# A change to a kernel

A Trainium2 kernel in raw Bass. Each change is traced through the code before it is run; then its result is given, and at the end why.

## The inputs

From the reference program:

~~~python
kernel_name = 'mk_flamingo_gated_d1_seqx_r8_4f330a'
~~~

The reference program's inputs, by name, type and shape:

~~~text
x: float32 [4, 256, 256]
ctx_1024: float32 [4, 64, 128]
mask_BxS2_bf1: bool [4, 64]
g_xattn: float32 [1]
g_ffn: float32 [1]
L0_xattn_Wq: float32 [256, 2048]
L0_xattn_Wk: float32 [128, 1024]
L0_xattn_Wv: float32 [128, 1024]
L0_xattn_Wo: float32 [2048, 256]
L0_ffn_gate_w: float32 [4, 256]
L0_ffn_w1: float32 [4, 512, 256]
L0_ffn_w3: float32 [4, 512, 256]
L0_ffn_w2: float32 [4, 256, 512]
L0_ffn_sw1: float32 [256, 256]
L0_ffn_sw3: float32 [256, 256]
L0_ffn_sw2: float32 [256, 256]
~~~

## The kernel

This version passes the check below. Parts that the changes do not touch are left out, as marked.

~~~python
import math
from contextlib import ExitStack
import concourse.bass as bass
from concourse import mybir
F32 = mybir.dt.float32
F32R = mybir.dt.float32r
BF16 = mybir.dt.bfloat16
I32 = mybir.dt.int32
U32 = mybir.dt.uint32
U8 = mybir.dt.uint8
ALU = mybir.AluOpType
ACT = mybir.ActivationFunctionType
AX = mybir.AxisListType
P = 128
NB, T, D = 4, 256, 256
S, DV = 64, 128
NH, NG, HD = 16, 8, 128
KD = D // P
NT = NB * T // P
TPB = T // P
NE, H, HS = 4, 512, 256
JE, JS = H // P, HS // P
NM = JS + NE * JE
SW = NH * S
KVQ = 2 * HD + 2 * D
UPC = 2 * KD * P
FFC = UPC + D
REG = 2 * SW * KD
NBLK = 2 * NT + NE - 1
NJ = NT
NCOL = NE * NJ + NE - 1
RS = 4
SCALE = float(HD) ** -0.5
EPS = 1e-5
MASKED = 1e30
HALVES = [(0, 4), (4, 8)]
GROUPS = [(0, 4), (4, 8)]
FIRST = (2 * 4 * P - NE * (P - 1) + P - 1) // P
def wait(eng, sem, n):
    if isinstance(n, int) and n <= 0:
        return
    eng.wait_ge(sem, n)
def build(nc, x, ctxT_kv0, mask, gates, kvq, wo, gwT, ffn, ident_c, before_c, out):
    with ExitStack() as ctx:
        def sb(name, shape, dt=F32):
            return ctx.enter_context(nc.sbuf_tensor(name, shape, dt))
        def sem(name):
            return ctx.enter_context(nc.semaphore(name))
        reg = sb("reg", [P, 2 * NB * REG], F32R)
        reg_at = nc.sbuf_base - 2 * NB * REG * 4
        def over(name, at, shape, dt):
            return nc.alloc_sbuf_tensor_at(name, shape, dt, offset=reg_at + at * 4)
        x_sb = sb("x_sb", [P, NT * D])
        xT_hi = sb("xT_hi", [P, KD, NT * P], F32R)
        xT_lo = sb("xT_lo", [P, KD, NT * P], F32R)
        PT_hi = sb("PT_hi", [P, NG, P], F32R)
        PT_lo = sb("PT_lo", [P, NG, P], F32R)
        w_hi = sb("w_hi", [P, JS, FFC], F32R)
        w_lo = sb("w_lo", [P, JS, FFC], F32R)
# ... lines 60 to 64 left out
        before = sb("before", [P, NE * NE])
# ... lines 66 to 72 left out
        tg = sb("tg", [P, 2])
# ... lines 74 to 139 left out
        WE = JE * FFC
# ... lines 141 to 144 left out
        sT = [over("sT_first", SP3, [P, 2, JS, 4 * P], F32R), over("sT_rest", SP2 + 2048, [P, 2, JS, 4 * P], F32R)]
# ... lines 146 to 152 left out
        s_hid = hid_f
# ... lines 154 to 157 left out
        VT = probs[:, 1, 0:2 * NB * S].rearrange("p (s n) -> p s n", s=2)
# ... lines 159 to 164 left out
        x2d = nc.dram_tensor("x2d", (NT * P, D), F32, kind="Internal").ap()
        bankP, bankQ, bankR, bankS = [ctx.enter_context(nc.psum_tensor(f"bank{c}", [P, 2, 512], F32)) for c in "PQRS"]
        scores_ps = [bankP, bankQ]
        up_ps = [bankP, bankQ]
        su_ps = [(bankP[:, 0, :], bankP[:, 1, :]), (bankQ[:, 0, :], bankR[:, 0, :])]
        turn_ps = bankS[:, 0, :]
        y_acc = bankS[:, 1, 0:D]
        sd_ps = [bankQ[:, 1, 0:D], y_acc]
        x2t_ps = [bankS[:, int(n == NT - 2), 0:D] for n in range(NT)]
        pv_acc = [{NT - 3: bankP[:, 0, 0:D], NT - 2: bankP[:, 1, 0:D]}.get(n, y_acc) for n in range(NT)]
        route_ps = [bankQ[:, 1, :], bankR[:, 1, :]]
# ... lines 176 to 198 left out
        pv_ps, x1_ok, st2, mv2_ok = sem("pv_ps"), sem("x1_ok"), sem("st2"), sem("mv2_ok")
# ... lines 200 to 206 left out
        lists, route, spot_ok, sel_ok, comb_ok, wpart = sem("lists"), sem("route"), sem("spot_ok"), sem("sel_ok"), sem("comb_ok"), sem("wpart")
        selw_ok, tok_ps, wgt_ps, settled, list_ok = sem("selw_ok"), sem("tok_ps"), sem("wgt_ps"), sem("settled"), sem("list_ok")
        tokt_ok, wgt_ok, tok_ok = sem("tokt_ok"), sem("wgt_ok"), sem("tok_ok")
        s_up, s_silu, s_gate, s_hi, s_lo, s_dn = [sem(n) for n in ("s_up", "s_silu", "s_gate", "s_hi", "s_lo", "s_dn")]
        xf_ok, base_st = sem("xf_ok"), sem("base_st")
        gx_ld = [sem(f"gx_ld{i}") for i in range(4)]
        g_ps, g_hi, g_lo = sem("g_ps"), sem("g_hi"), sem("g_lo")
        u_ps, h_silu, h_gate, h_ps, h_hi, h_lo, y_ps, y_ok, y_add = [sem(n) for n in (
            "u_ps", "h_silu", "h_gate", "h_ps", "h_hi", "h_lo", "y_ps", "y_ok", "y_add")]
        def split3(eng, acc, l_hi, l_lo, r_hi, r_lo, start, stop, **kw):
            eng.matmul(acc, l_hi, r_hi, start=start, stop=False, **kw)
            eng.matmul(acc, l_hi, r_lo, start=False, stop=False, **kw)
            return eng.matmul(acc, l_lo, r_hi, start=False, stop=stop, **kw)
        def by_head(ap):
            return ap.rearrange("p (h s) -> p h s", s=S)
        def xtile(n):
            return x_sb[:, bass.ds(n * D, D)]
        def cols(n):
            return slice(n * P, (n + 1) * P)
        block = ctx.enter_context(nc.Block())
        @block.sync
        def _(sp):
# ... lines 229 to 235 left out
            def load_ffn(m):
                if m >= RS:
                    sp.wait_ge(wf_lo, m - RS + 1)
                s = (m + 2) % RS
                sp.dma_start(raw[:, s, :], ffn[m]).then_inc(ffn_ld[s], 16)
            def store_x2(n):
                sp.wait_ge(xn2_ok, n + 1)
                sp.dma_start(x2d[cols(n), :], xn2[:, n % 2, :]).then_inc(x2_st[n % 2], 16)
# ... lines 244 to 275 left out
                load_ffn(2 * n + 7)
            store_x2(6)
            store_x2(7)
            for n in range(NT):
                sp.wait_ge(xf_ok, n + 1)
                sp.dma_start(out[cols(n), :], xtile(n)).then_inc(base_st, 16)
            sp.wait_ge(base_st, 16 * NT)
            sp.wait_ge(y_add, 16 * NBLK)
        @block.tensor
        def _(pe):
            def keys_values(g, s, n):
                if isinstance(g, int) and g == 0:
# ... lines 288 to 356 left out
            def attend(n, q):
                if q == 0:
                    wait(pe, x1_ok, n if n < NT - 3 else NT - 3 if n == NT - 1 else 0)
                    if n == NT - 3:
                        pe.wait_ge(sub_ok, NT - 1)
                pe.wait_ge(pt_lo, n * 2 + q + 1)
                for g in range(q * NG // 2, (q + 1) * NG // 2):
                    mm = split3(pe, pv_acc[n], PT_hi[:, g, :], PT_lo[:, g, :], VO_hi[:, n // TPB, g, :], VO_lo[:, n // TPB, g, :],
                                g == 0, g == NG - 1)
                if q == 1:
                    mm.then_inc(pv_ps, 1)
# ... lines 368 to 374 left out
            def turn_x2(n):
                pe.wait_ge(xn2_ok, n + 1)
                if n == NT - 2:
                    pe.wait_ge(x1_ok, NT)
                else:
                    wait(pe, lg_rd, min(n, NT - 2))
                for k in range(KD):
                    mm = pe.transpose(x2t_ps[n][:, k * P:(k + 1) * P], xn2[:, n % 2, k * P:(k + 1) * P], ident[:, :])
                mm.then_inc(x2_ps, 1)
            def gate_logits(n):
                pe.wait_ge(x2_lo, n + 1)
                for k in range(KD):
                    for i, half in enumerate((xT_hi, xT_lo)):
                        mm = pe.matmul(x2t_ps[n][:, 0:2 * NE], half[:, k, cols(n)], gw[:, k, :], start=k + i == 0, stop=k + i == KD)
                mm.then_inc(lg_ps, 1)
            def shared_up(u, mat):
                hf, j = divmod(u, JS)
                t = slice(hf * 4 * P, (hf + 1) * 4 * P)
                pe.wait_ge(x2_lo, 4 * hf + 4)
                wait(pe, s_gate, u - 1)
                for k in range(KD):
                    c = slice((mat * KD + k) * P, (mat * KD + k + 1) * P)
                    mm = split3(pe, su_ps[j][mat], w_hi[:, j, c], w_lo[:, j, c], xT_hi[:, k, t], xT_lo[:, k, t], k == 0, k == KD - 1)
                mm.then_inc(s_up, 1)
            def shared_down(n):
                hf = n // 4
                pe.wait_ge(s_lo, JS * (hf + 1))
                wait(pe, xf_ok, n - 1)
                if n == 0:
                    pe.wait_ge(settled, 1)
                if n == 1:
                    pe.wait_ge(lg_rd, NT - 1)
                for j in range(JS):
                    mm = split3(pe, sd_ps[n % 2], sT[hf][:, 0, j, cols(n % 4)], sT[hf][:, 1, j, cols(n % 4)],
                                w_hi[:, j, UPC:FFC], w_lo[:, j, UPC:FFC], j == 0, j == JS - 1)
                mm.then_inc(s_dn, 1)
            def places(h):
                t0, t1 = GROUPS[h]
                pe.wait_ge(keep_ok, h + 1)
# ... lines 414 to 426 left out
            def token_table(h):
                pe.wait_ge(sel_ok, h + 1)
                if h == 0:
                    pe.wait_ge(pt_lo, 2 * NT)
                else:
                    pe.wait_ge(wgt_ok, 1)
                for t in range(GROUPS[h][1]):
                    for e in range(NE):
                        mm = pe.matmul(tab_ps[:, e, 0:2, :], spot[:, t * NE + e, :], sel[:, t * NE + e, :, :],
                                       start=t + e == 0, stop=t == GROUPS[h][1] - 1, skip_group_check=True)
                mm.then_inc(tok_ps, 1)
            def weight_table(h):
                pe.wait_ge(selw_ok, h + 1)
                if h == 0:
                    pe.wait_ge(settled, 2)
                else:
                    pe.wait_ge(tokt_ok, 2)
                for t in range(GROUPS[h][1]):
                    for e in range(NE):
                        mm = pe.matmul(tab_ps[:, e, 2:5, :], spot[:, t * NE + e, :], selw[:, t * NE + e, :, :],
                                       start=t + e == 0, stop=t == GROUPS[h][1] - 1, skip_group_check=True)
                mm.then_inc(wgt_ps, 1)
            def turn_block(i):
                pe.wait_ge(gx_ld[i % 4], 16 * (i // 4 + 1))
                if i == 0:
                    pe.wait_ge(lg_rd, NT)
                wait(pe, g_lo, i)
                for k in range(KD):
                    mm = pe.transpose(turn_ps[:, k * P:(k + 1) * P], x_blk[:, i % 4, k * P:(k + 1) * P], ident[:, :])
                mm.then_inc(g_ps, 1)
            def expert_of(i):
                if i in (0, FIRST):
                    pe.wait_ge(list_ok, 1 if i == 0 else 2)
                return pe.value_load(exp_of[0:1, i:i + 1], min_val=0, max_val=NE - 1)
            def up_block(i, e, between):
                pe.wait_ge(g_lo, i + 1)
                wait(pe, h_gate, i - 1)
                if i == 0:
                    pe.wait_ge(s_gate, 2 * JS)
                hi = e_hi[:, bass.ds(e, 1), :].rearrange("p a (j c) -> p (a j) c", c=FFC)
                lo = e_lo[:, bass.ds(e, 1), :].rearrange("p a (j c) -> p (a j) c", c=FFC)
                for mat in range(2):
# ... lines 469 to 475 left out
            def turn_hidden(i):
                pe.wait_ge(h_gate, i + 1)
                wait(pe, h_lo, i)
                for j in range(JE):
                    mm = pe.transpose(hid_ps[:, j * P:(j + 1) * P], hid_f[:, i % 2, j * P:(j + 1) * P], ident[:, :])
                mm.then_inc(h_ps, 1)
            def down_block(i, e):
                pe.wait_ge(h_lo, i + 1)
                wait(pe, y_ok, i)
                hi = e_hi[:, bass.ds(e, 1), :].rearrange("p a (j c) -> p (a j) c", c=FFC)
                lo = e_lo[:, bass.ds(e, 1), :].rearrange("p a (j c) -> p (a j) c", c=FFC)
                for j in range(JE):
                    o = slice(j * P, (j + 1) * P)
                    mm = split3(pe, y_acc, hT_hi[:, i % 2, o], hT_lo[:, i % 2, o], hi[:, j, UPC:FFC], lo[:, j, UPC:FFC],
                                j == 0, j == JE - 1)
                mm.then_inc(y_ps, 1)
# ... lines 492 to 534 left out
            attend(6, 1)
            turn_p(7, 1)
            gate_logits(4)
            attend(7, 0)
            turn_x2(5)
            attend(7, 1)
            pe.wait_ge(wf_lo, JS)
            pe.wait_ge(x1_ok, NT - 1)
            shared_up(0, 0)
            places(0)
            shared_up(0, 1)
            gate_logits(5)
            turn_x2(6)
            pe.wait_ge(pt_lo, 2 * NT)
            shared_up(1, 0)
            turn_x2(7)
            shared_up(1, 1)
            gate_logits(6)
            shared_up(2, 0)
            shared_up(2, 1)
            gate_logits(7)
            shared_down(0)
            shared_down(1)
            token_table(0)
            shared_up(3, 0)
            shared_up(3, 1)
            shared_down(2)
            shared_down(3)
            e = [expert_of(0)]
            shared_down(4)
            shared_down(5)
            shared_down(6)
            turn_block(0)
            shared_down(7)
            pe.wait_ge(wf_lo, NM)
            for i in range(NBLK):
                if i + 1 < NBLK:
                    turn_block(i + 1)
                if i == 1:
                    pe.wait_ge(xf_ok, NT)
                if i == 2:
                    token_table(1)
                up_block(i, e[i], lambda: turn_hidden(i - 1) if i > 0 else None)
                if i == 0:
# ... lines 579 to 582 left out
                    weight_table(0)
                if i > 0:
                    down_block(i - 1, e[i - 1])
                if i == 5:
                    weight_table(1)
            turn_hidden(NBLK - 1)
            down_block(NBLK - 1, e[NBLK - 1])
        @block.scalar
        def _(act):
            def split_wq(g, s, n):
                act.wait_ge(kvq_ld[s], (n + 1) * 16)
                wait(act, a_ps, (g - 1) * 2)
                act.copy(w_hi[:, s, 0:2 * D], raw_kvq[:, s, 2 * HD:KVQ]).then_inc(wq_hi, 1)
            def split_k(g, s):
                act.wait_ge(kv_ps, g + 1)
                act.copy(KT_hi[:, s, :], bankP[:, s, 0:NB * S]).then_inc(k_hi, 1)
# ... lines 599 to 630 left out
            def split_p(n, q):
                act.wait_ge(pt_ps, n * 2 + q + 1)
                act.copy(PT_hi[:, q * NG // 2:(q + 1) * NG // 2, :],
                         bankR[:, q, :].rearrange("p (g n) -> p g n", n=P)).then_inc(pt_hi, 1)
            def normal_x2(n):
                act.wait_ge(mrneg2_ok, n + 1)
                if n >= 2:
                    act.wait_ge(x2_ps, n - 1)
                    act.wait_ge(x2_st[n % 2], 16 * (n // 2))
                act.activation(xn2[:, n % 2, :], xtile(n), ACT.Identity, bias=mrneg2[:, n:n + 1], scale=rstd2[:, n:n + 1]).then_inc(xn2_ok, 1)
            def split_x2(n):
                act.wait_ge(x2_ps, n + 1)
                act.copy(xT_hi[:, :, cols(n)], x2t_ps[n].rearrange("p (k n) -> p k n", k=KD)).then_inc(x2_hi, 1)
            def split_w(m):
                s = (m + 2) % RS
                act.wait_ge(ffn_ld[s], (m // RS + 1) * 16)
                if m < JS:
                    act.wait_ge(a_ps, 2 * NG)
                    to = w_hi[:, m, :]
                else:
                    e, j = divmod(m - JS, JE)
                    act.wait_ge(*((sc_ps, 2 * TPB + e * TPB) if e < NE - 1 else (pv_ps, 2 * TPB)))
                    if e == NE - 2:
                        act.wait_ge(pv_ps, TPB)
                    to = e_hi[:, e, j * FFC:(j + 1) * FFC]
                act.copy(to, raw[:, s, :]).then_inc(wf_hi, 1)
            def raise_e(h):
                t0, t1 = GROUPS[h]
                act.wait_ge(lsub_ok, h + 1)
                act.activation(lexp[:, t0:t1, :], lsub[:, t0:t1, :], ACT.Exp).then_inc(lexp_ok, 1)
            def shared_silu(u):
                act.wait_ge(s_up, 2 * u + 1)
                if u == 0:
                    act.wait_ge(pv_ps, NT)
                wait(act, s_lo, u - 1)
                act.activation(s_hid[:, u % 2, :], su_ps[u % JS][0], ACT.Silu).then_inc(s_silu, 1)
            def shared_split(u):
                act.wait_ge(s_gate, u + 1)
                act.copy(sT[u // JS][:, 0, u % JS, :], s_hid[:, u % 2, :]).then_inc(s_hi, 1)
            def split_block(i):
                act.wait_ge(g_ps, i + 1)
                wait(act, u_ps, 2 * (i - 1))
                act.copy(gT_hi[:, i % 2, :], turn_ps[:, 0:D]).then_inc(g_hi, 1)
            def silu_block(i):
                act.wait_ge(u_ps, 2 * i + 1)
                if i == 0:
                    act.wait_ge(s_lo, 2 * JS)
                wait(act, h_ps, i - 1)
                act.activation(hid_f[:, i % 2, :], up_ps[i % 2][:, 0, :], ACT.Silu).then_inc(h_silu, 1)
            def split_hidden(i):
                act.wait_ge(h_ps, i + 1)
                if i == 0:
                    act.wait_ge(s_dn, NT)
                wait(act, y_ps, i - 1)
                act.copy(hT_hi[:, i % 2, :], hid_ps).then_inc(h_hi, 1)
            def tokens_of(i):
                if i in (0, FIRST):
                    act.wait_ge(list_ok, 1 if i == 0 else 2)
                    act.wait_ge(tokt_ok, 1 if i == 0 else 2)
                c = act.value_load(col[0:1, i:i + 1], min_val=0, max_val=(NE * NJ if i < FIRST else NCOL) - 1)
                act.copy(tok[:, i:i + 1], tok_tab[:, bass.ds(c, 1)]).then_inc(tok_ok, 1)
                return c
            def out_block(i, c):
                act.wait_ge(y_ps, i + 1)
                if i in (0, FIRST):
                    act.wait_ge(wgt_ok, 1 if i == 0 else 2)
                wait(act, y_add, 16 * (i - 3))
                act.activation(y_blk[:, i % 4, :], y_acc, ACT.Copy,
                               scale=(wgt_first if i < FIRST else wgt_tab)[:, bass.ds(c, 1)]).then_inc(y_ok, 1)
# ... lines 700 to 763 left out
            split_x2(5)
            raise_e(0)
            act.activation(warm[:, :], mhalf[:, 0:1], ACT.Silu)
            normal_x2(6)
            shared_silu(0)
            split_w(15)
            split_w(16)
            normal_x2(7)
            split_x2(6)
            shared_split(0)
            split_x2(7)
            shared_silu(1)
            split_w(17)
            shared_split(1)
            shared_silu(2)
            c = [tokens_of(0)]
            shared_split(2)
            shared_silu(3)
            c.append(tokens_of(1))
            shared_split(3)
            for i in range(2, FIRST - 1):
                c.append(tokens_of(i))
            raise_e(1)
            split_block(0)
            c.append(tokens_of(FIRST - 1))
            for i in range(NBLK):
                if i + 1 < NBLK:
                    split_block(i + 1)
                if i > 0:
                    split_hidden(i - 1)
                if i == 0:
                    act.activation(warm[:, :], mhalf[:, 0:1], ACT.Silu)
                if i > 1 and i + FIRST - 1 - (i == 2) < NBLK:
                    c.append(tokens_of(i + FIRST - 1 - (i == 2)))
                silu_block(i)
                if i > 0:
                    out_block(i - 1, c[i - 1])
                if i == 2:
                    c.append(tokens_of(FIRST + 1))
            split_hidden(NBLK - 1)
            out_block(NBLK - 1, c[NBLK - 1])
        @block.vector
        def _(dve):
            def split_kv(g, s):
                dve.wait_ge(k_hi, g + 1)
                dve.tensor_tensor(KT_lo[:, s, :], bankP[:, s, 0:NB * S], KT_hi[:, s, :].bitcast(F32), ALU.subtract)
                wait(dve, vo_ps, (g - 1) * 2)
                dve.tensor_copy(VT[:, s, :], bankP[:, s, NB * S:]).then_inc(kv_sb, 1)
            def evict_query_side(g):
# ... lines 813 to 872 left out
            def split_p(n, q):
                dve.wait_ge(pt_hi, n * 2 + q + 1)
                o = slice(q * NG // 2, (q + 1) * NG // 2)
                dve.tensor_tensor(PT_lo[:, o, :], bankR[:, q, :].rearrange("p (g n) -> p g n", n=P),
                                  PT_hi[:, o, :].bitcast(F32), ALU.subtract).then_inc(pt_lo, 1)
            def add_attention(n):
                dve.wait_ge(pv_ps, n + 1)
                b = n // TPB
                dve.scalar_tensor_tensor(xtile(n), pv_acc[n], tga[:, b:b + 1], xtile(n), ALU.mult, ALU.add).then_inc(x1_ok, 1)
            def statistics(n):
                dve.wait_ge(x1_ok, n + 1)
                dve.bn_stats(stats2[:, n * 6:n * 6 + 6], xtile(n)).then_inc(st2, 1)
            def aggregate(n):
                dve.wait_ge(st2, n + 1)
                dve.bn_aggr(mv2[:, n * 2:n * 2 + 2], stats2[:, n * 6:n * 6 + 6]).then_inc(mv2_ok, 1)
            def split_x2(n):
                dve.wait_ge(x2_hi, n + 1)
                dve.tensor_tensor(xT_lo[:, :, cols(n)], x2t_ps[n].rearrange("p (k n) -> p k n", k=KD),
                                  xT_hi[:, :, cols(n)].bitcast(F32), ALU.subtract).then_inc(x2_lo, 1)
            def read_logits(n):
                dve.wait_ge(lg_ps, n + 1)
                dve.tensor_reduce(logits[:, n, :], x2t_ps[n][:, 0:2 * NE].rearrange("p (i e) -> p e i", i=2), AX.X, ALU.add).then_inc(lg_rd, 1)
            def shared_gate(u):
                dve.wait_ge(s_silu, u + 1)
                dve.wait_ge(s_up, 2 * u + 2)
                dve.tensor_tensor(s_hid[:, u % 2, :], su_ps[u % JS][1], s_hid[:, u % 2, :], ALU.mult).then_inc(s_gate, 1)
            def shared_split(u):
                dve.wait_ge(s_hi, u + 1)
                dve.tensor_tensor(sT[u // JS][:, 1, u % JS, :], s_hid[:, u % 2, :],
                                  sT[u // JS][:, 0, u % JS, :].bitcast(F32), ALU.subtract).then_inc(s_lo, 1)
            def add_shared(n):
                dve.wait_ge(s_dn, n + 1)
                dve.scalar_tensor_tensor(xtile(n), sd_ps[n % 2], tg[:, 1:2], xtile(n), ALU.mult, ALU.add).then_inc(xf_ok, 1)
            def below_largest(h):
                t0, t1 = GROUPS[h]
                lg = logits[:, t0:t1, :]
                dve.wait_ge(lg_rd, t1)
                dve.tensor_reduce(lmax[:, t0:t1], lg, AX.X, ALU.max).then_inc(largest, 1)
                dve.wait_ge(largest, h + 1)
                dve.tensor_tensor(lsub[:, t0:t1, :], lg, lmax[:, t0:t1].unsqueeze(2).to_broadcast([P, t1 - t0, NE]),
                                  ALU.subtract).then_inc(lsub_ok, 1)
            def choose(h):
# ... lines 915 to 930 left out
                dve.wait_ge(route, k + 4)
                dve.tensor_reduce(rank[:, t0:t1, :], pairs(gt), AX.X, ALU.add).then_inc(route, 1)
                dve.wait_ge(route, k + 5)
                dve.tensor_scalar(keep16[:, t0:t1, :], rank[:, t0:t1, :], 2.0, None, ALU.is_lt).then_inc(keep_ok, 1)
                dve.tensor_scalar(rest[:, t0:t1, :], rank[:, t0:t1, :], 2.0, None, ALU.is_ge).then_inc(wpart, 1)
                dve.tensor_scalar(keep[:, t0:t1, :], rank[:, t0:t1, :], 2.0, tg[:, 1:2], ALU.is_lt, ALU.mult).then_inc(wpart, 1)
                dve.wait_ge(wpart, h * 8 + 1)
                dve.tensor_tensor(rest[:, t0:t1, :], rest[:, t0:t1, :], from_end[:, t0:t1].unsqueeze(2).to_broadcast([P, nt, NE]),
                                  ALU.mult).then_inc(wpart, 1)
            def settle(h):
                t0, t1 = GROUPS[h]
                a, z = t0 * NE, t1 * NE
                k = h * 9 + 5
                dve.wait_ge(place_done, h + 1)
                dve.wait_ge(wpart, h * 8 + 3)
                dve.tensor_tensor(place[:, a:z].rearrange("p (t e) -> p t e", e=NE), place_ps[h][:, t0:t1, :], rest[:, t0:t1, :],
                                  ALU.add).then_inc(route, 1)
                dve.tensor_scalar(count_i[:, :], count_ps[h], float(h * (P - 1)), None, ALU.add).then_inc(settled, 1)
                dve.wait_ge(route, k + 1)
                dve.tensor_scalar(slot[:, a:z], place[:, a:z], P - 1, None, ALU.bitwise_and).then_inc(route, 1)
                dve.tensor_scalar(blk[:, a:z], place[:, a:z], 7, None, ALU.logical_shift_right).then_inc(route, 1)
            def spots(h, t0, t1):
                a, z = t0 * NE, t1 * NE
                dve.wait_ge(route, h * 9 + 8)
                dve.tensor_tensor(spot[:, a:z, :], iota_j[:, :].unsqueeze(1).to_broadcast([P, z - a, P]),
                                  slot[:, a:z].unsqueeze(2).to_broadcast([P, z - a, P]), ALU.is_equal).then_inc(spot_ok, 1)
            def select(h):
                a, z = GROUPS[h][0] * NE, GROUPS[h][1] * NE
                n = z - a
                dve.tensor_tensor(hit[:, a:z, :], iota_j[:, 0:NJ].unsqueeze(1).to_broadcast([P, n, NJ]),
                                  blk[:, a:z].unsqueeze(2).to_broadcast([P, n, NJ]), ALU.is_equal).then_inc(route, 1)
                dve.wait_ge(route, h * 9 + 9)
                dve.wait_ge(spot_ok, 2 * h + 2)
                dve.tensor_tensor(sel[:, a:z, :, :], hit[:, a:z, :].unsqueeze(2).to_broadcast([P, n, 2, NJ]),
                                  val[:, a:z, 0:2].unsqueeze(3).to_broadcast([P, n, 2, NJ]), ALU.mult).then_inc(sel_ok, 1)
            def weigh(h):
                t0, t1 = GROUPS[h]
                a, z = t0 * NE, t1 * NE
                n, k = z - a, h * 8 + 3
                dve.wait_ge(lexp_ok, h + 1)
                dve.tensor_reduce(lsum[:, t0:t1], lexp[:, t0:t1, :], AX.X, ALU.add).then_inc(wpart, 1)
                dve.wait_ge(wpart, k + 1)
                dve.reciprocal(lrcp[:, t0:t1], lsum[:, t0:t1]).then_inc(wpart, 1)
                dve.wait_ge(wpart, k + 2)
                dve.tensor_tensor(lexp[:, t0:t1, :], lexp[:, t0:t1, :], lrcp[:, t0:t1].unsqueeze(2).to_broadcast([P, t1 - t0, NE]),
                                  ALU.mult).then_inc(wpart, 1)
# ... lines 977 to 1029 left out
            def read_tokens(h):
                dve.wait_ge(tok_ps, h + 1)
                with nc.allow_low_precision("small whole numbers"):
                    dve.tensor_reduce(tok_tab[:, 0:NE * NJ].rearrange("p (e j) -> p e j", e=NE),
                                      tab_ps[:, :, 0:2, :].rearrange("p e v j -> p e j v"), AX.X, ALU.add).then_inc(tokt_ok, 1)
                dve.wait_ge(tokt_ok, h + 1)
            def read_weights(h):
                dve.wait_ge(wgt_ps, h + 1)
                dve.tensor_reduce((wgt_first, wgt_tab)[h][:, 0:NE * NJ].rearrange("p (e j) -> p e j", e=NE),
                                  tab_ps[:, :, 2:5, :].rearrange("p e v j -> p e j v"), AX.X, ALU.add).then_inc(wgt_ok, 1)
            def split_block(i):
                dve.wait_ge(g_hi, i + 1)
                dve.tensor_tensor(gT_lo[:, i % 2, :], turn_ps[:, 0:D], gT_hi[:, i % 2, :].bitcast(F32), ALU.subtract).then_inc(g_lo, 1)
            def gate_block(i):
                dve.wait_ge(h_silu, i + 1)
                dve.wait_ge(u_ps, 2 * i + 2)
                dve.tensor_tensor(hid_f[:, i % 2, :], up_ps[i % 2][:, 1, :], hid_f[:, i % 2, :], ALU.mult).then_inc(h_gate, 1)
            def split_hidden(i):
                dve.wait_ge(h_hi, i + 1)
                dve.tensor_tensor(hT_lo[:, i % 2, :], hid_ps, hT_hi[:, i % 2, :].bitcast(F32), ALU.subtract).then_inc(h_lo, 1)
# ... lines 1050 to 1131 left out
            split_p(6, 1)
            statistics(5)
            aggregate(5)
            split_p(7, 0)
            split_x2(4)
            add_attention(6)
            statistics(6)
            split_p(7, 1)
            aggregate(6)
            read_logits(4)
            below_largest(0)
            choose(0)
            split_x2(5)
            add_attention(7)
            statistics(7)
            aggregate(7)
            settle(0)
            spots(0, 0, 2)
            read_logits(5)
            shared_gate(0)
            split_x2(6)
            spots(0, 2, 4)
            split_x2(7)
            shared_gate(1)
            shared_split(0)
            read_logits(6)
            shared_split(1)
            select(0)
            list_first()
            shared_gate(2)
            read_logits(7)
            read_tokens(0)
            add_shared(0)
            shared_split(2)
            add_shared(1)
            below_largest(1)
            shared_gate(3)
            add_shared(2)
            shared_split(3)
            add_shared(3)
            add_shared(4)
            weigh(0)
            add_shared(5)
            split_block(0)
            add_shared(6)
            add_shared(7)
            choose(1)
            for i in range(NBLK):
                if i + 1 < NBLK:
                    split_block(i + 1)
                if i == 2:
                    read_tokens(1)
                if i > 0:
                    split_hidden(i - 1)
                gate_block(i)
                if i == 0:
                    settle(1)
                    spots(1, 4, 6)
                    spots(1, 6, 8)
                if i == 1:
                    read_weights(0)
                    select(1)
                    list_rest()
                if i == 4:
                    weigh(1)
                if i == 5:
                    read_weights(1)
            split_hidden(NBLK - 1)
        @block.gpsimd
        def _(pool):
            def split_wq(g, s):
                pool.wait_ge(wq_hi, g + 1)
                pool.tensor_tensor(w_lo[:, s, 0:2 * D], raw_kvq[:, s, 2 * HD:KVQ], w_hi[:, s, 0:2 * D].bitcast(F32),
                                   ALU.subtract).then_inc(wq_lo, 1)
            def finish_x(h):
                t0, t1 = HALVES[h]
# ... lines 1208 to 1215 left out
            def scale_x2(n):
                pool.wait_ge(mv2_ok, n + 1)
                pool.tensor_scalar(vare2[:, n:n + 1], mv2[:, n * 2 + 1:n * 2 + 2], EPS, None, ALU.add).then_inc(vare2_ok, 1)
                pool.wait_ge(vare2_ok, n + 1)
                pool.tensor_tensor(rstd2[:, n:n + 1], vare2[:, n:n + 1], mhalf[:, n:n + 1], ALU.pow).then_inc(rstd2_ok, 1)
                pool.wait_ge(rstd2_ok, n + 1)
                pool.tensor_scalar(mrneg2[:, n:n + 1], mv2[:, n * 2:n * 2 + 1], -1.0, rstd2[:, n:n + 1], ALU.mult, ALU.mult).then_inc(mrneg2_ok, 1)
            def split_w(m):
                pool.wait_ge(wf_hi, m + 1)
                if m < JS:
                    lo, hi = w_lo[:, m, :], w_hi[:, m, :]
                else:
                    e, j = divmod(m - JS, JE)
                    lo, hi = (w[:, e, j * FFC:(j + 1) * FFC] for w in (e_lo, e_hi))
                pool.tensor_tensor(lo, raw[:, (m + 2) % RS, :], hi.bitcast(F32), ALU.subtract).then_inc(wf_lo, 1)
            def gather(i):
                if i in (0, FIRST):
                    for s in range(2):
                        pool.wait_ge(x2_st[s], 32 if i == 0 else 64)
                pool.wait_ge(tok_ok, i + 1)
                wait(pool, g_ps, i - 3)
                pool.indirect_dma_start(out=x_blk[:, i % 4, :], out_offset=None, in_=x2d[:, :],
                                        in_offset=bass.IndirectOffsetOnAxis(ap=tok[:, i:i + 1], axis=0),
                                        bounds_check=NT * P - 1).then_inc(gx_ld[i % 4], 16)
            def scatter(i):
                pool.wait_ge(y_ok, i + 1)
                if i == 0:
                    pool.wait_ge(base_st, 16 * NT)
                wait(pool, y_add, 16 * i)
                pool.indirect_dma_start(out=out[:, :], out_offset=bass.IndirectOffsetOnAxis(ap=tok[:, i:i + 1], axis=0),
                                        in_=y_blk[:, i % 4, :], in_offset=None, bounds_check=NT * P - 1,
                                        compute_op=ALU.add).then_inc(y_add, 16)
            pool.memset(ones16[:, :], 1.0).then_inc(made_ok, 1)
            pool.iota(iota_j[:, :], [[1, P]], base=0, channel_multiplier=0, allow_small_or_imprecise_dtypes=True)
# ... lines 1250 to 1285 left out
            scale_x2(5)
            split_w(13)
            scale_x2(6)
            pool.wait_ge(wpart, 3)
            split_w(14)
            scale_x2(7)
            split_w(15)
            split_w(16)
            split_w(17)
            for i in range(FIRST):
                gather(i)
            for i in range(NBLK):
                scatter(i)
                if i + FIRST < NBLK:
                    gather(i + FIRST)
def kernel(x, ctx_1024, mask_BxS2_bf1, g_xattn, g_ffn, L0_xattn_Wq, L0_xattn_Wk, L0_xattn_Wv, L0_xattn_Wo,
# ... lines 1302 to 1332 left out
    for name, v in arrays.items():
        v = np.ascontiguousarray(v)
        feed[f"{name}_dram"] = v
        args.append(nc.dram_tensor(f"{name}_dram", v.shape, _mybir.dt.from_np(v.dtype), kind="ExternalInput").ap())
    out = nc.dram_tensor("out_dram", (NB * T, D), F32, kind="ExternalOutput").ap()
# ... lines 1338 to 1341 left out
~~~

## The check

Each version is built for the chip and then run in the instruction-level simulator with its race detector on. The run must end, and the outputs must be finite and agree with the reference within bounds. A version can fail by a data race, a semaphore race, a deadlock, NaN or inf, wrong values, a read of memory that it has not written, or a refusal by the build. The simulator fills memory that was never written with NaN and refuses most reads of bytes that still belong to an earlier tile.

## Change 1, to the kernel above

~~~diff
--- before.py
+++ after.py
@@ -35,6 +35,7 @@
 MASKED = 1e30
 HALVES = [(0, 4), (4, 8)]
 GROUPS = [(0, 4), (4, 8)]
+NF = 4
 FIRST = (2 * 4 * P - NE * (P - 1) + P - 1) // P
 def wait(eng, sem, n):
     if isinstance(n, int) and n <= 0:
@@ -166,10 +167,12 @@
         bankP, bankQ, bankR, bankS = [ctx.enter_context(nc.psum_tensor(f"bank{c}", [P, 2, 512], F32)) for c in "PQRS"]
         scores_ps = [bankP, bankQ]
         up_ps = [bankP, bankQ]
-        su_ps = [(bankP[:, 0, :], bankP[:, 1, :]), (bankQ[:, 0, :], bankR[:, 0, :])]
+        su_ps = [(bankP[:, 0, :], bankP[:, 1, :]), (bankQ[:, 0, :], bankR[:, 0, :]),
+                 (bankQ[:, 0, :], bankQ[:, 1, :]), (bankP[:, 0, :], bankP[:, 1, :])]
         turn_ps = bankS[:, 0, :]
         y_acc = bankS[:, 1, 0:D]
-        sd_ps = [bankQ[:, 1, 0:D], y_acc]
+        sd_ps = [b[:, h, 0:D] for b, h in ((bankQ, 1), (bankS, 1), (bankQ, 0), (bankR, 0),
+                                           (bankR, 1), (bankS, 0), (bankR, 0), (bankS, 1))]
         x2t_ps = [bankS[:, int(n == NT - 2), 0:D] for n in range(NT)]
         pv_acc = [{NT - 3: bankP[:, 0, 0:D], NT - 2: bankP[:, 1, 0:D]}.get(n, y_acc) for n in range(NT)]
         route_ps = [bankQ[:, 1, :], bankR[:, 1, :]]
@@ -209,6 +212,8 @@
         tokt_ok, wgt_ok, tok_ok = sem("tokt_ok"), sem("wgt_ok"), sem("tok_ok")
         s_up, s_silu, s_gate, s_hi, s_lo, s_dn = [sem(n) for n in ("s_up", "s_silu", "s_gate", "s_hi", "s_lo", "s_dn")]
         xf_ok, base_st = sem("xf_ok"), sem("base_st")
+        back_ld, last_st = sem("back_ld"), sem("last_st")
+        sd_half = sem("sd_half")
         gx_ld = [sem(f"gx_ld{i}") for i in range(4)]
         g_ps, g_hi, g_lo = sem("g_ps"), sem("g_hi"), sem("g_lo")
         u_ps, h_silu, h_gate, h_ps, h_hi, h_lo, y_ps, y_ok, y_add = [sem(n) for n in (
@@ -276,11 +281,21 @@
                 load_ffn(2 * n + 7)
             store_x2(6)
             store_x2(7)
-            for n in range(NT):
+            sp.wait_ge(x1_ok, NT)
+            sp.dma_start(out[NF * P:, :].rearrange("(t p) d -> p t d", p=P),
+                         x_sb[:, NF * D:].rearrange("p (t d) -> p t d", d=D)).then_inc(base_st, 16)
+            for n in range(NF):
                 sp.wait_ge(xf_ok, n + 1)
                 sp.dma_start(out[cols(n), :], xtile(n)).then_inc(base_st, 16)
-            sp.wait_ge(base_st, 16 * NT)
+            sp.wait_ge(base_st, 16 * (NF + 1))
             sp.wait_ge(y_add, 16 * NBLK)
+            sp.dma_start(x_sb[:, NF * D:].rearrange("p (t d) -> p t d", d=D),
+                         out[NF * P:, :].rearrange("(t p) d -> p t d", p=P)).then_inc(back_ld, 16)
+            for n in range(NF, NT):
+                sp.wait_ge(xf_ok, n + 1)
+                sp.dma_start(out[cols(n), :], xtile(n)).then_inc(last_st, 16)
+            sp.wait_ge(y_add, 16 * NBLK)
+            sp.wait_ge(last_st, 16 * (NT - NF))
         @block.tensor
         def _(pe):
             def keys_values(g, s, n):
@@ -391,23 +406,31 @@
                 hf, j = divmod(u, JS)
                 t = slice(hf * 4 * P, (hf + 1) * 4 * P)
                 pe.wait_ge(x2_lo, 4 * hf + 4)
-                wait(pe, s_gate, u - 1)
+                if u >= JS:
+                    pe.wait_ge(h_gate, NBLK - 1 if u == JS else NBLK)
                 for k in range(KD):
                     c = slice((mat * KD + k) * P, (mat * KD + k + 1) * P)
-                    mm = split3(pe, su_ps[j][mat], w_hi[:, j, c], w_lo[:, j, c], xT_hi[:, k, t], xT_lo[:, k, t], k == 0, k == KD - 1)
+                    mm = split3(pe, su_ps[u][mat], w_hi[:, j, c], w_lo[:, j, c], xT_hi[:, k, t], xT_lo[:, k, t], k == 0, k == KD - 1)
                 mm.then_inc(s_up, 1)
-            def shared_down(n):
-                hf = n // 4
-                pe.wait_ge(s_lo, JS * (hf + 1))
-                wait(pe, xf_ok, n - 1)
-                if n == 0:
+            def shared_down(n, j):
+                hf = n // NF
+                if n == 0 and j == 0:
+                    pe.wait_ge(s_lo, JS)
                     pe.wait_ge(settled, 1)
-                if n == 1:
+                if n == 1 and j == 0:
                     pe.wait_ge(lg_rd, NT - 1)
-                for j in range(JS):
-                    mm = split3(pe, sd_ps[n % 2], sT[hf][:, 0, j, cols(n % 4)], sT[hf][:, 1, j, cols(n % 4)],
-                                w_hi[:, j, UPC:FFC], w_lo[:, j, UPC:FFC], j == 0, j == JS - 1)
-                mm.then_inc(s_dn, 1)
+                if n == NF and j == 0:
+                    pe.wait_ge(s_lo, JS + 1)
+                if n == NF + 2 and j == 0:
+                    pe.wait_ge(h_lo, NBLK)
+                if n == NT - 1 and j == 0:
+                    pe.wait_ge(y_ok, NBLK)
+                if n in (NF, NF + 2) and j == 1:
+                    pe.wait_ge(s_lo, JS + 2 + (n - NF) // 2)
+                mm = split3(pe, sd_ps[n], sT[hf][:, 0, j, cols(n % NF)], sT[hf][:, 1, j, cols(n % NF)],
+                            w_hi[:, j, UPC:FFC], w_lo[:, j, UPC:FFC], j == 0, j == JS - 1)
+                if j == JS - 1:
+                    mm.then_inc(s_dn, 1)
             def places(h):
                 t0, t1 = GROUPS[h]
                 pe.wait_ge(keep_ok, h + 1)
@@ -462,7 +485,7 @@
                 pe.wait_ge(g_lo, i + 1)
                 wait(pe, h_gate, i - 1)
                 if i == 0:
-                    pe.wait_ge(s_gate, 2 * JS)
+                    pe.wait_ge(s_gate, JS)
                 hi = e_hi[:, bass.ds(e, 1), :].rearrange("p a (j c) -> p (a j) c", c=FFC)
                 lo = e_lo[:, bass.ds(e, 1), :].rearrange("p a (j c) -> p (a j) c", c=FFC)
                 for mat in range(2):
@@ -535,44 +558,37 @@
             attend(6, 1)
             turn_p(7, 1)
             gate_logits(4)
+            places(0)
             attend(7, 0)
             turn_x2(5)
             attend(7, 1)
             pe.wait_ge(wf_lo, JS)
             pe.wait_ge(x1_ok, NT - 1)
             shared_up(0, 0)
-            places(0)
             shared_up(0, 1)
             gate_logits(5)
             turn_x2(6)
             pe.wait_ge(pt_lo, 2 * NT)
             shared_up(1, 0)
-            turn_x2(7)
+            token_table(0)
             shared_up(1, 1)
             gate_logits(6)
-            shared_up(2, 0)
-            shared_up(2, 1)
+            turn_x2(7)
+            shared_down(0, 0)
+            shared_down(0, 1)
             gate_logits(7)
-            shared_down(0)
-            shared_down(1)
-            token_table(0)
-            shared_up(3, 0)
-            shared_up(3, 1)
-            shared_down(2)
-            shared_down(3)
+            for n in range(1, NF):
+                shared_down(n, 0)
+                shared_down(n, 1)
             e = [expert_of(0)]
-            shared_down(4)
-            shared_down(5)
-            shared_down(6)
             turn_block(0)
-            shared_down(7)
             pe.wait_ge(wf_lo, NM)
             for i in range(NBLK):
                 if i + 1 < NBLK:
                     turn_block(i + 1)
                 if i == 1:
-                    pe.wait_ge(xf_ok, NT)
-                if i == 2:
+                    pe.wait_ge(xf_ok, NF)
+                if i == 3:
                     token_table(1)
                 up_block(i, e[i], lambda: turn_hidden(i - 1) if i > 0 else None)
                 if i == 0:
@@ -583,10 +599,18 @@
                     weight_table(0)
                 if i > 0:
                     down_block(i - 1, e[i - 1])
-                if i == 5:
+                if i == 6:
                     weight_table(1)
             turn_hidden(NBLK - 1)
+            shared_up(2, 0)
             down_block(NBLK - 1, e[NBLK - 1])
+            shared_up(2, 1)
+            shared_up(3, 0)
+            shared_up(3, 1)
+            pe.wait_ge(g_lo, NBLK)
+            for j in range(JS):
+                for n in range(NF, NT):
+                    shared_down(n, j)
         @block.scalar
         def _(act):
             def split_wq(g, s, n):
@@ -662,11 +686,16 @@
                 act.wait_ge(s_up, 2 * u + 1)
                 if u == 0:
                     act.wait_ge(pv_ps, NT)
-                wait(act, s_lo, u - 1)
-                act.activation(s_hid[:, u % 2, :], su_ps[u % JS][0], ACT.Silu).then_inc(s_silu, 1)
+                if u >= JS:
+                    act.wait_ge(h_ps, NBLK - 1 if u == JS else NBLK)
+                act.activation(s_hid[:, (u + u // JS) % 2, :], su_ps[u][0], ACT.Silu).then_inc(s_silu, 1)
             def shared_split(u):
                 act.wait_ge(s_gate, u + 1)
-                act.copy(sT[u // JS][:, 0, u % JS, :], s_hid[:, u % 2, :]).then_inc(s_hi, 1)
+                act.copy(sT[u // JS][:, 0, u % JS, :], s_hid[:, (u + u // JS) % 2, :]).then_inc(s_hi, 1)
+            def shared_split_half(hf):
+                act.wait_ge(s_gate, 4 + hf)
+                c = slice(hf * 2 * P, (hf + 1) * 2 * P)
+                act.copy(sT[1][:, 0, 1, c], s_hid[:, 0, c]).then_inc(s_hi, 1)
             def split_block(i):
                 act.wait_ge(g_ps, i + 1)
                 wait(act, u_ps, 2 * (i - 1))
@@ -674,13 +703,13 @@
             def silu_block(i):
                 act.wait_ge(u_ps, 2 * i + 1)
                 if i == 0:
-                    act.wait_ge(s_lo, 2 * JS)
+                    act.wait_ge(s_lo, JS)
                 wait(act, h_ps, i - 1)
                 act.activation(hid_f[:, i % 2, :], up_ps[i % 2][:, 0, :], ACT.Silu).then_inc(h_silu, 1)
             def split_hidden(i):
                 act.wait_ge(h_ps, i + 1)
                 if i == 0:
-                    act.wait_ge(s_dn, NT)
+                    act.wait_ge(s_dn, NF)
                 wait(act, y_ps, i - 1)
                 act.copy(hT_hi[:, i % 2, :], hid_ps).then_inc(h_hi, 1)
             def tokens_of(i):
@@ -764,28 +793,24 @@
             split_x2(5)
             raise_e(0)
             act.activation(warm[:, :], mhalf[:, 0:1], ACT.Silu)
+            split_w(15)
             normal_x2(6)
             shared_silu(0)
-            split_w(15)
             split_w(16)
-            normal_x2(7)
             split_x2(6)
             shared_split(0)
+            normal_x2(7)
+            shared_silu(1)
+            c = [tokens_of(0)]
+            split_w(17)
+            c.append(tokens_of(1))
             split_x2(7)
-            shared_silu(1)
-            split_w(17)
             shared_split(1)
-            shared_silu(2)
-            c = [tokens_of(0)]
-            shared_split(2)
-            shared_silu(3)
-            c.append(tokens_of(1))
-            shared_split(3)
             for i in range(2, FIRST - 1):
                 c.append(tokens_of(i))
-            raise_e(1)
             split_block(0)
             c.append(tokens_of(FIRST - 1))
+            raise_e(1)
             for i in range(NBLK):
                 if i + 1 < NBLK:
                     split_block(i + 1)
@@ -793,15 +818,24 @@
                     split_hidden(i - 1)
                 if i == 0:
                     act.activation(warm[:, :], mhalf[:, 0:1], ACT.Silu)
-                if i > 1 and i + FIRST - 1 - (i == 2) < NBLK:
-                    c.append(tokens_of(i + FIRST - 1 - (i == 2)))
+                if i == 3:
+                    c.append(tokens_of(FIRST))
+                if i == 4:
+                    c.append(tokens_of(FIRST + 2))
+                if i > 4 and i + FIRST - 1 < NBLK:
+                    c.append(tokens_of(i + FIRST - 1))
                 silu_block(i)
                 if i > 0:
                     out_block(i - 1, c[i - 1])
-                if i == 2:
-                    c.append(tokens_of(FIRST + 1))
+                if i in (3, 4):
+                    c.append(tokens_of(FIRST + 1 if i == 3 else FIRST + 3))
             split_hidden(NBLK - 1)
+            shared_silu(2)
             out_block(NBLK - 1, c[NBLK - 1])
+            shared_split(2)
+            shared_silu(3)
+            shared_split_half(0)
+            shared_split_half(1)
         @block.vector
         def _(dve):
             def split_kv(g, s):
@@ -895,14 +929,27 @@
             def shared_gate(u):
                 dve.wait_ge(s_silu, u + 1)
                 dve.wait_ge(s_up, 2 * u + 2)
-                dve.tensor_tensor(s_hid[:, u % 2, :], su_ps[u % JS][1], s_hid[:, u % 2, :], ALU.mult).then_inc(s_gate, 1)
+                o = (u + u // JS) % 2
+                dve.tensor_tensor(s_hid[:, o, :], su_ps[u][1], s_hid[:, o, :], ALU.mult).then_inc(s_gate, 1)
+            def shared_gate_half(hf):
+                c = slice(hf * 2 * P, (hf + 1) * 2 * P)
+                if hf == 0:
+                    dve.wait_ge(s_silu, 4)
+                    dve.wait_ge(s_up, 8)
+                dve.tensor_tensor(s_hid[:, 0, c], su_ps[3][1][:, c], s_hid[:, 0, c], ALU.mult).then_inc(s_gate, 1)
+            def shared_split_half(hf):
+                c = slice(hf * 2 * P, (hf + 1) * 2 * P)
+                dve.wait_ge(s_hi, 4 + hf)
+                dve.tensor_tensor(sT[1][:, 1, 1, c], s_hid[:, 0, c], sT[1][:, 0, 1, c].bitcast(F32), ALU.subtract).then_inc(s_lo, 1)
             def shared_split(u):
                 dve.wait_ge(s_hi, u + 1)
-                dve.tensor_tensor(sT[u // JS][:, 1, u % JS, :], s_hid[:, u % 2, :],
+                dve.tensor_tensor(sT[u // JS][:, 1, u % JS, :], s_hid[:, (u + u // JS) % 2, :],
                                   sT[u // JS][:, 0, u % JS, :].bitcast(F32), ALU.subtract).then_inc(s_lo, 1)
             def add_shared(n):
                 dve.wait_ge(s_dn, n + 1)
-                dve.scalar_tensor_tensor(xtile(n), sd_ps[n % 2], tg[:, 1:2], xtile(n), ALU.mult, ALU.add).then_inc(xf_ok, 1)
+                if n == NF:
+                    dve.wait_ge(back_ld, 16)
+                dve.scalar_tensor_tensor(xtile(n), sd_ps[n], tg[:, 1:2], xtile(n), ALU.mult, ALU.add).then_inc(xf_ok, 1)
             def below_largest(h):
                 t0, t1 = GROUPS[h]
                 lg = logits[:, t0:t1, :]
@@ -934,7 +981,7 @@
                 dve.tensor_scalar(keep16[:, t0:t1, :], rank[:, t0:t1, :], 2.0, None, ALU.is_lt).then_inc(keep_ok, 1)
                 dve.tensor_scalar(rest[:, t0:t1, :], rank[:, t0:t1, :], 2.0, None, ALU.is_ge).then_inc(wpart, 1)
                 dve.tensor_scalar(keep[:, t0:t1, :], rank[:, t0:t1, :], 2.0, tg[:, 1:2], ALU.is_lt, ALU.mult).then_inc(wpart, 1)
-                dve.wait_ge(wpart, h * 8 + 1)
+                dve.wait_ge(wpart, h * 3 + 1)
                 dve.tensor_tensor(rest[:, t0:t1, :], rest[:, t0:t1, :], from_end[:, t0:t1].unsqueeze(2).to_broadcast([P, nt, NE]),
                                   ALU.mult).then_inc(wpart, 1)
             def settle(h):
@@ -942,7 +989,7 @@
                 a, z = t0 * NE, t1 * NE
                 k = h * 9 + 5
                 dve.wait_ge(place_done, h + 1)
-                dve.wait_ge(wpart, h * 8 + 3)
+                dve.wait_ge(wpart, h * 3 + 3)
                 dve.tensor_tensor(place[:, a:z].rearrange("p (t e) -> p t e", e=NE), place_ps[h][:, t0:t1, :], rest[:, t0:t1, :],
                                   ALU.add).then_inc(route, 1)
                 dve.tensor_scalar(count_i[:, :], count_ps[h], float(h * (P - 1)), None, ALU.add).then_inc(settled, 1)
@@ -966,7 +1013,7 @@
             def weigh(h):
                 t0, t1 = GROUPS[h]
                 a, z = t0 * NE, t1 * NE
-                n, k = z - a, h * 8 + 3
+                n, k = z - a, h * 5 + 6
                 dve.wait_ge(lexp_ok, h + 1)
                 dve.tensor_reduce(lsum[:, t0:t1], lexp[:, t0:t1, :], AX.X, ALU.add).then_inc(wpart, 1)
                 dve.wait_ge(wpart, k + 1)
@@ -1132,6 +1179,7 @@
             split_p(6, 1)
             statistics(5)
             aggregate(5)
+            choose(0)
             split_p(7, 0)
             split_x2(4)
             add_attention(6)
@@ -1140,63 +1188,64 @@
             aggregate(6)
             read_logits(4)
             below_largest(0)
-            choose(0)
+            settle(0)
             split_x2(5)
+            spots(0, 0, 2)
             add_attention(7)
             statistics(7)
+            spots(0, 2, 4)
             aggregate(7)
-            settle(0)
-            spots(0, 0, 2)
+            select(0)
+            shared_gate(0)
             read_logits(5)
-            shared_gate(0)
+            list_first()
+            read_tokens(0)
             split_x2(6)
-            spots(0, 2, 4)
+            shared_split(0)
+            shared_gate(1)
+            read_logits(6)
             split_x2(7)
-            shared_gate(1)
-            shared_split(0)
-            read_logits(6)
             shared_split(1)
-            select(0)
-            list_first()
-            shared_gate(2)
             read_logits(7)
-            read_tokens(0)
-            add_shared(0)
-            shared_split(2)
-            add_shared(1)
             below_largest(1)
-            shared_gate(3)
-            add_shared(2)
-            shared_split(3)
-            add_shared(3)
-            add_shared(4)
-            weigh(0)
-            add_shared(5)
             split_block(0)
-            add_shared(6)
-            add_shared(7)
-            choose(1)
+            for n in range(NF):
+                add_shared(n)
             for i in range(NBLK):
                 if i + 1 < NBLK:
                     split_block(i + 1)
-                if i == 2:
-                    read_tokens(1)
+                if i == 0:
+                    choose(1)
                 if i > 0:
                     split_hidden(i - 1)
+                if i == 1:
+                    spots(1, 4, 6)
+                if i == 2:
+                    select(1)
+                if i == 3:
+                    read_tokens(1)
                 gate_block(i)
                 if i == 0:
                     settle(1)
-                    spots(1, 4, 6)
-                    spots(1, 6, 8)
+                    weigh(0)
                 if i == 1:
                     read_weights(0)
-                    select(1)
+                    spots(1, 6, 8)
+                if i == 2:
                     list_rest()
-                if i == 4:
+                if i == 5:
                     weigh(1)
-                if i == 5:
+                if i == 6:
                     read_weights(1)
             split_hidden(NBLK - 1)
+            shared_gate(2)
+            shared_split(2)
+            shared_gate_half(0)
+            shared_gate_half(1)
+            shared_split_half(0)
+            shared_split_half(1)
+            for n in range(NF, NT):
+                add_shared(n)
         @block.gpsimd
         def _(pool):
             def split_wq(g, s):
@@ -1240,7 +1289,7 @@
             def scatter(i):
                 pool.wait_ge(y_ok, i + 1)
                 if i == 0:
-                    pool.wait_ge(base_st, 16 * NT)
+                    pool.wait_ge(base_st, 16 * (NF + 1))
                 wait(pool, y_add, 16 * i)
                 pool.indirect_dma_start(out=out[:, :], out_offset=bass.IndirectOffsetOnAxis(ap=tok[:, i:i + 1], axis=0),
                                         in_=y_blk[:, i % 4, :], in_offset=None, bounds_check=NT * P - 1,
@@ -1286,15 +1335,22 @@
             scale_x2(5)
             split_w(13)
             scale_x2(6)
-            pool.wait_ge(wpart, 3)
             split_w(14)
+            split_w(15)
             scale_x2(7)
-            split_w(15)
             split_w(16)
+            gather(0)
+            gather(1)
             split_w(17)
-            for i in range(FIRST):
+            for i in range(2, FIRST):
                 gather(i)
-            for i in range(NBLK):
+            scatter(0)
+            scatter(1)
+            gather(FIRST)
+            scatter(2)
+            gather(FIRST + 1)
+            gather(FIRST + 2)
+            for i in range(3, NBLK):
                 scatter(i)
                 if i + FIRST < NBLK:
                     gather(i + FIRST)
~~~

### Trace

1. The diff in order.
   - `NF = 4` is added.
   - `su_ps` grows to four pairs (P0/P1, Q0/R0, Q0/Q1, P0/P1). `sd_ps` becomes eight entries (Q1, S1, Q0, R0, R1, S0, R0, S1).
   - `back_ld`, `last_st` and `sd_half` are new.
   - SP: one base store of tiles 4..7, four stores of tiles 0..3, a read-back and four last stores.
   - PE: `shared_up` and `shared_down` get new waits, `shared_down` is split by `j`, `places(0)` and `token_table(0)` move earlier, and units 2, 3 go to the tail.
   - ACT: `s_hid` slot is `(u + u // JS) % 2`, with half splits, reordered `split_w`/`tokens_of`, and a tail.
   - DVE: half gates and splits, new `wpart` constants, reordering, and a tail.
   - Pool: `wait_ge(wpart, 3)` removed, gathers and scatters reordered, `base_st` target 80.

2. Does `out` still get the right sum? `FIRST` = 643 // 128 = 5 and `NBLK` = 19. Tiles 4..7 are stored after `sp.wait_ge(x1_ok, NT)` as x1. Scatters start after `base_st` 80, which is all five DMAs, so no partial count matters. SP waits `y_add` 304, reads back into `x_sb`, and DVE adds after `back_ld` 16. Value: x1 + experts + gated shared. Stores follow `xf_ok` 5..8. The DMA page demands exactly this completion wait between dependent DMAs, and each link has one.

3. Does the read-back overwrite `x_sb` bytes still being read? `normal_x2` reads are covered because `store_x2(7)` made SP wait `xn2_ok` 8. The base store is covered by `base_st`. Statistics feed `mrneg2`, so they precede `xn2_ok`.

4. `wpart` constants: the order is now choose(0) 3, choose(1) 3, weigh(0) 5, weigh(1). choose waits 1 and 4, settle waits 3 and 6, weigh starts at 6 and 11: `h * 5 + 6`. The values match. `route` keeps its order choose 5, settle 3, select 1 for each half, so 8/9 and 17/18 hold. `spot_ok` is 2 before select(0) and 4 before select(1), since `spots(1, 6, 8)` sits at i == 1.

5. choose(0) on DVE now precedes `below_largest(0)`. Does it lose `wait_ge(lg_rd, 4)`? The first lines of choose are left out. `read_logits(3)` must be in the left-out DVE part, because no printed read precedes `read_logits(4)`. Whether choose has its own wait is not visible; no fault follows from printed lines.

6. `places(0)` before `attend(7, 0)`: it writes `route_ps[0]` = Q1. Bank Q held tile 7 scores, and the transposes `turn_p(7, 1)` precede it; the wait inside is left out. It needs `keep_ok` 1 from choose(0), which precedes `split_p(7, 0)` on DVE and needs nothing from attend(7). No cycle. settle(0) frees Q1, and `shared_down(0, 0)` waits `settled` 1.

7. Middle order, cycles?
   - PE `token_table(0)` needs `sel_ok` 1; DVE select(0) needs pv_ps 8, x2_hi 6 and place_done 1, all from earlier work.
   - ACT `normal_x2(6)` precedes `shared_silu(0)` and needs `mrneg2_ok` 7, before Pool `split_w(14)`. ACT `split_w(15)` needs its load, gated by `wf_lo` 12.
   - ACT `tokens_of(0)` needs `read_tokens(0)`, reached after `gate_logits(5)` and `shared_up(1, 0)`; neither needs later ACT work.
   - `turn_x2(7)` waits `lg_rd` 6, freeing S0. PE `shared_down(0, 0)` waits `s_lo` 2, and DVE `shared_split(1)` comes before `read_logits(7)`. It runs through.

8. Removed Pool wait `wpart` 3: it stood before `split_w(14)`, whose printed writes go to `e_lo`. Choose's scratch location is left out, but ACT's `e_hi` writes had no such wait. It cannot be shown to guard bytes.

9. First `shared_down` banks: n = 1 (S1) waits `lg_rd` 7. Q0 and R0 were read by silu(1) and gate(1), both before `s_lo` 2. The removed `xf_ok` wait is not needed because the four banks differ. up_block(0) uses P after `s_gate` 2; bank Q and y_acc wait for `xf_ok` 4 at i == 1. DVE runs all four `add_shared` before its loop, so no cycle there.

10. Loop second half. `token_table(1)` at PE i == 3 needs `sel_ok` 2 (DVE i == 2) and `wgt_ok` 1 (i == 1). list_rest follows gate_block(2). ACT `tokens_of(5)` at i == 3 follows split_hidden(2), and DVE `read_tokens(1)` follows its split_hidden(2), before gate_block(3). weigh(1) at 5, weight_table(1) at 6, read_weights(1) at 6, out_block(5) at ACT i == 6: in order. PE's `expert_of` calls after 0 are left out. Tokens: 0..4, then 5, 6 at i = 3, 7, 8 at 4, 9 at 5, up to 18 at 14; nineteen in all.

11. Pool: gathers 0..4, scatters 0, 1, gather 5, scatter 2, gathers 6, 7, then scatter(3)/gather(8), up to gather(18) at 13. gather(7) needs `tok_ok` 8, from ACT i == 4, where out_block(3) has no positive `y_add` target. out_block(6) needs 48, supplied by scatter(2). Slot reuse: gather(5) waits `g_ps` 2, so slot 1 was read.

12. Tail `shared_up(2, ·)` writes bank Q after `h_gate` 18, and block 17 was its last user. `shared_up(3, ·)` writes P after 19. silu(2) writes slot 1 after `h_ps` 18, silu(3) slot 0 after 19. Correct parity.

13. Tail counts: gate(2) gives `s_gate` 3, halves 4 and 5. ACT splits wait 3, 4, 5 and raise `s_hi` to 3, 4, 5. DVE raises `s_lo` to 3, 4, 5. PE j = 0 waits 3; j = 1 waits 4 at n = 4 and 5 at n = 6. Columns 0..255 serve tiles 4, 5, and the rest tiles 6, 7.

14. Four accumulation groups are open together. Would a start flag clear another's bits? On the PSUM page's rule the clear covers one 2 KiB bank, and R1, S0, R0, S1 are four banks. S0 is guarded by `g_lo` 19, S1 by `y_ok` 19, and R0 by `h_lo` 19. R1 was last touched by the second-half routing work, and read_weights(1) (DVE i == 6) lies before `g_lo` 19.

15. Does `sT[1]` hit live bytes, say hT? ACT writes it after out_block(18), hence `y_ps` 19, so hT is dead. xT for tiles 4..7 and shared weights must survive the loop. They are own allocations, though overlays in left-out lines cannot be excluded.

16. `sd_half` is unused. The new operands (half-width PSUM reads by DVE, F32R outputs) are of kinds already present. No fault is found. The riskiest new access is the read-back of `out` into `x_sb`, closed by `sp.wait_ge(y_add, 16 * NBLK)` and `dve.wait_ge(back_ld, 16)`. What remains uncertain is choose's unseen wait and unseen overlays. The forecast is a pass.

Verdict before the run: it passes the check (chance of passing: 80 in 100).

### Result

The version passed the check. It also gave the right result on a Trainium2 chip.

## Why change 1 passed

A near version deadlocked:

~~~text
DeadlockException: Deadlock detected!
simulate(): machine quiescent with 14 timeline(s) still parked — deadlock:
  Core 0: DVE waits for an instruction of its own.
  The program has branches, so an instruction said to be still to come may never run.
  Core 0: DVE is stuck at I-5367 (TensorTensor, kernel.py:985): wpart (Sem181) is 5 and must be >= 9. DVE I-5367 (TensorTensor, kernel.py:985) would add 1, but DVE is stuck at it; 10 more instructions would add to it.
[cut]
~~~

From that version to this one:

~~~diff
--- before.py
+++ after.py
@@ -982,5 +982,5 @@
                 dve.tensor_scalar(rest[:, t0:t1, :], rank[:, t0:t1, :], 2.0, None, ALU.is_ge).then_inc(wpart, 1)
                 dve.tensor_scalar(keep[:, t0:t1, :], rank[:, t0:t1, :], 2.0, tg[:, 1:2], ALU.is_lt, ALU.mult).then_inc(wpart, 1)
-                dve.wait_ge(wpart, h * 8 + 1)
+                dve.wait_ge(wpart, h * 3 + 1)
                 dve.tensor_tensor(rest[:, t0:t1, :], rest[:, t0:t1, :], from_end[:, t0:t1].unsqueeze(2).to_broadcast([P, nt, NE]),
                                   ALU.mult).then_inc(wpart, 1)
@@ -990,5 +990,5 @@
                 k = h * 9 + 5
                 dve.wait_ge(place_done, h + 1)
-                dve.wait_ge(wpart, h * 8 + 3)
+                dve.wait_ge(wpart, h * 3 + 3)
                 dve.tensor_tensor(place[:, a:z].rearrange("p (t e) -> p t e", e=NE), place_ps[h][:, t0:t1, :], rest[:, t0:t1, :],
                                   ALU.add).then_inc(route, 1)
@@ -1014,5 +1014,5 @@
                 t0, t1 = GROUPS[h]
                 a, z = t0 * NE, t1 * NE
-                n, k = z - a, h * 8 + 3
+                n, k = z - a, h * 5 + 6
                 dve.wait_ge(lexp_ok, h + 1)
                 dve.tensor_reduce(lsum[:, t0:t1], lexp[:, t0:t1, :], AX.X, ALU.add).then_inc(wpart, 1)
@@ -1223,4 +1223,6 @@
                 if i == 2:
                     select(1)
+                if i == 3:
+                    read_tokens(1)
                 gate_block(i)
                 if i == 0:
@@ -1232,6 +1234,4 @@
                 if i == 2:
                     list_rest()
-                if i == 3:
-                    read_tokens(1)
                 if i == 5:
                     weigh(1)
~~~

DVE now runs `choose(1)` at i == 0, before `weigh(0)`, so the fixed `wpart` targets could most easily have broken. `choose(0)` leaves 3. In `choose(1)` the `rest` and `keep` operations raise it to 4 and 5, and `dve.wait_ge(wpart, h * 3 + 1)` asks for 4. `settle(1)` asks for 6, which is the count after `choose(1)`. `weigh(0)` starts from 6, so `k = h * 5 + 6` makes `k + 1` equal to 7.

The near version kept `h * 8 + 1`, which assumed that `weigh(0)` had already run. Its message says `wpart` "is 5 and must be >= 9", with DVE stuck at the TensorTensor that would add 1. That is 3 + 2 against 8 + 1: the missing increments come later on the same queue. The rule comes from the code and the message: an engine cannot wait for increments that it issues afterwards.

The old `settle` target of 11 would also have blocked at 6 (not run). The old `weigh` target of 4 was already met, so it would not have held the reciprocal (not run).

The near version also read tokens after `gate_block(3)`. ACT's `tokens_of(FIRST)` needs `tokt_ok` 2 before `silu_block(3)`, which `gate_block(3)` needs. That is a second cycle, not run; `read_tokens(1)` before `gate_block(i)` avoids it.

The trace in hindsight. The forecast was right. Step 4 decided it: choose waits 1 and 4, settle 3 and 6, weigh starts at 6 and 11, the recounted constants. The near version hung on the old choose target of 9; the old settle and weigh targets were not reached. Step 10 noted that `read_tokens(1)` comes before `gate_block(3)`, the order that avoids the second cycle. Step 16 names the read-back as riskiest, while the near run points at `wpart`. Step 5 (the start of `choose`), step 8 (scratch bytes behind the removed Pool wait), step 14 (`hid_ps` and `tab_ps` banks) and step 15 (overlays) rest on left-out lines. The count of 11 in step 4 also needs five `weigh` increments, of which three are printed. The simulator pass shows no fault there in that run, and the reported chip result was right; neither shows the left-out waits or addresses.

To carry over. When blocks that increment one shared counting semaphore are reordered on an engine, recount every wait on it in the new program order. A target above the count blocks the engine for good when the missing increments come later on its own queue, and a target that an earlier wait of the engine already covered orders nothing new.
